# A change to a kernel

A Trainium2 kernel in raw Bass. Each change is traced through the code before it is run; then its result is given, and at the end why.

## The inputs

From the reference program:

~~~python
kernel_name = 'mk_conv_seq_d2_conv_nhwc512_r4_d6e3ec'
~~~

The reference program's inputs, by name, type and shape:

~~~text
x: float32 [8, 32, 32, 128]
L0_conv_ln_scale: float32 [128]
L0_conv_ln_bias: float32 [128]
L0_conv_w_qkv: float32 [128, 384]
L0_conv_b_qkv: float32 [384]
L0_conv_w_out: float32 [128, 128]
L0_conv_b_out: float32 [128]
L1_conv_Win: float32 [128, 128]
L1_conv_b_in: float32 [128]
L1_conv_Wq: float32 [128, 128]
L1_conv_Wk: float32 [128, 128]
L1_conv_Wv: float32 [128, 128]
L1_conv_g1: float32 [128]
L1_conv_be1: float32 [128]
L1_conv_g2: float32 [128]
L1_conv_be2: float32 [128]
L1_conv_Wf1: float32 [128, 256]
L1_conv_bf1: float32 [256]
L1_conv_Wf2: float32 [256, 128]
L1_conv_bf2: float32 [128]
L1_conv_Wout: float32 [128, 128]
L1_conv_bout: float32 [128]
~~~

## The kernel

This version passes the check below. Parts that the changes do not touch are left out, as marked.

~~~python
import concourse.bass as bass
from concourse import mybir
from contextlib import ExitStack
P = 128
IMAGES, SIDE, C = 8, 32, 128
T = SIDE * SIDE
TILES = T // P
HALF = 512
HEADS, HD = 8, 16
PAIRS = HEADS // 2
PARTS = 3
ROWS1 = PARTS * 2 * HD
# ... lines 13 to 19 left out
SCALE = HD ** -0.5
SAFE_SQUARES = 60 / SCALE * 2 / 1.02
LN0_EPS, LN1_EPS = 1e-6, 1e-3
# ... lines 23 to 39 stand in the diff
def two_layers(nc, x, ln_scale, ln_bias, w_qkv, b_qkv, w_out, b_out, Win, b_in, Wq, Wk, Wv, g1, be1, g2, be2,
               Wf1, bf1, Wf2, bf2, Wout, bout, out):
# ... lines 42 to 48 left out
    with ExitStack() as ctx:
        def sb(name, shape, dt=fp32):
            return ctx.enter_context(nc.sbuf_tensor(name, shape, dt))
        def sem(name):
            return ctx.enter_context(nc.semaphore(name))
# ... lines 54 to 58 left out
        LNS, LNB, BQ, BK, G1, BE1, G2, BE2, BO, BF2 = (cols[:, i:i + 1] for i in (0, 1, 2, 3, 4, 5, 6, 7, 10, 11))
# ... lines 60 to 62 left out
        wow = sb("wow", [P, C])
# ... lines 64 to 66 left out
        ident = sb("ident", [P, P])
# ... lines 68 to 77 left out
        qh, ql, kh, kl = (sb(n, [P, T], f32r) for n in ("qh", "ql", "kh", "kl"))
        v_new = sb("v_new", [P, TILES, C])
        Qs = sb("Qs", [P, PAIRS, T], f32r)
        Ks = sb("Ks", [P, PAIRS, T], f32r)
# ... lines 82 to 89 stand in the diff
        pooled, pkv = sb("pooled", [P, POS]), sb("pkv", [POS, 2 * C])
        q1h, q1l = sb("q1h", [P, T], f32r), sb("q1l", [P, T], f32r)
        Q1s = sb("Q1s", [ROWS1 + 1, PAIRS, T], f32r)
# ... lines 93 to 97 left out
        rB, rsel, rcol = sb("rB", [POS, POS]), sb("rsel", [POS, POS]), sb("rcol", [POS, 1])
        rgt, rank, hot = sb("rgt", [POS, POS]), sb("rank", [POS, 1]), sb("hot", [POS, HEADS, TOPK])
# ... lines 100 to 107 stand in the diff
        A = ctx.enter_context(nc.psum_tensor("A", [P, HALF], fp32))
        BC = [ctx.enter_context(nc.psum_tensor(f"BC{i}", [P, HALF], fp32)) for i in range(2)]
        qkv_in, fold_in, weights_in = sem("qkv_in"), sem("fold_in"), sem("weights_in")
        first_filled = sem("first_filled")
        first_act, first_dve = sem("first_act"), sem("first_dve")
        first_steps = sem("first_steps")
        consts = sem("consts")
        vsetup = sem("vsetup")
        folded = sem("folded")
# ... lines 117 to 120 left out
        a_filled, a_drained = sem("a_filled"), sem("a_drained")
        b_filled = [sem("b_filled"), sem("c_filled")]
        b_drained = [sem("b_drained"), sem("c_drained")]
        ln0_ready, xn_ready, that_ready = sem("ln0_ready"), sem("xn_ready"), sem("that_ready")
        before_done = sem("before_done")
        att_done = sem("att_done")
        after_done = sem("after_done")
        squares_first, squares_ready = sem("squares_first"), sem("squares_ready")
        tokx_moved = sem("tokx_moved")
        means_ready = sem("means_ready")
        va_ready = sem("va_ready")
# ... lines 132 to 138 stand in the diff
        out_done = sem("out_done")
        sp_passed, pool_passed, pe_passed, dve_passed = sem("sp_passed"), sem("pool_passed"), sem("pe_passed"), sem("dve_passed")
        STACK_DMAS = 2 * (2 * PARTS + 1)
# ... lines 142 to 147 stand in the diff
            turns[1] += 1
            return turns[0] + turns[1]
        def half(t, h):
            return t[:, h * HALF:(h + 1) * HALF]
# ... lines 152 to 155 left out
        def wait_for_flag(eng, base):
# ... lines 157 to 162 left out
        def _(sp):
# ... lines 164 to 168 left out
            def stack(n, j, drained, q_turns, k_turns):
# ... lines 170 to 181 left out
                for a in range(2):
                    r = HD * (2 * j + a)
                    for part, k in enumerate((kh, kl, kh)):
                        d = 64 * a + HD * part
                        sp.dma_start(Ks[d:d + HD, j, :].bitcast(fp32), k[r:r + HD, :].bitcast(fp32)).then_inc(stack_in[j], 16)
            def row_maximum(n):
                sp.wait_ge(mneg_ready, n + 1)
                for h in range(HEADS):
                    r = 64 * (h % 2) + MROW
                    sp.dma_start(Qs[r:r + 1, h // 2, :].rearrange("o (t q) -> o t q", t=TILES).bitcast(fp32),
                                 mneg[h * TILES:(h + 1) * TILES, :].bitcast(fp32)).then_inc(mrow_in, 16)
            def stack1(n):
# ... lines 194 to 206 stand in the diff
                    sp.wait_ge(b_drained[h], (n + 1) * (AFTER // 2))
                    sp.dma_start(dst[:, 4 * h:4 * h + 4, :], tiles4(Y, h)).then_inc(out_done, 16)
# ... lines 209 to 229 left out
            for dst, src in ((wq1_s[:, :], Wq), (wkv1_s[:, 0:C], Wk), (wkv1_s[:, C:2 * C], Wv), (wf1_s[:, :], Wf1),
# ... lines 231 to 233 left out
                sp.dma_start(dst, src).then_inc(weights_in, 16)
            def image(n, base, first=False, last=False, load=True):
                wait_for_flag(sp, base)
                sp.sem_inc(sp_passed, 1)
                with sp.If(sp.value_load(flag[0:1, 0:1], min_val=0, max_val=HEADS) > 0):
# ... lines 239 to 251 stand in the diff
                if not last:
# ... lines 253 to 261 stand in the diff
        @block.gpsimd
        def _(pool):
            def wait(signal, value):
                pool.wait_ge(signal, value)
                pool.sem_inc(pool_passed, 1)
            def step(n, ins):
                ins.then_inc(consts, 1)
                pool.wait_ge(consts, n)
# ... lines 270 to 275 left out
            step(5, pool.affine_select(out=head_mask[:, :], in_=head_mask[:, :], compare_op=ALU.is_ge, fill=0.0,
                                       base=HD - 1, pattern=[[HD, HEADS]], channel_multiplier=-1))
# ... lines 278 to 297 left out
            def means_share(n):
                wait(fold_added, 3)
                wait(ln0_ready, n + 1)
                if not (isinstance(n, int) and n == 0):
                    wait(tokx_moved, n)
                for t in range(TILES):
                    ins = pool.tensor_scalar(tokx_new[:, t, :], win_sum[:, :], ln0[:, 0, t:t + 1], None, ALU.mult)
                ins.then_inc(means_ready, 1)
            def square(n, k_turn):
                wait(a_drained, k_turn)
                for i, part in enumerate((qh, kh)):
# ... lines 309 to 316 stand in the diff
            for j in range(PAIRS):
# ... lines 318 to 327 stand in the diff
                    wait(a_drained, base)
                pool.tensor_tensor(tokx[:, :, :], tokx_new[:, :, :], tok_bias[:, :].unsqueeze(1).to_broadcast([P, TILES, C]),
                                   ALU.add).then_inc(tokx_moved, 1)
                if not last:
                    normalise(xn, X, ln0, ln0_ready, n + 2, xn_ready)
                if not first:
                    q1_rest(n - 1)
                if not last:
                    square(n + 1, v_turn - V_TURN + KQ_TURN)
                    means_share(n + 1)
                    place_v(n + 1, 0, a_drained, v_turn)
                    place_v(n + 1, 1, a_drained, v_turn)
# ... lines 340 to 347 stand in the diff
            def b_turn(n, k):
                b, before = k % 2, n * (AFTER // 2) + k // 2
                if not (isinstance(before, int) and before == 0):
                    pe.wait_ge(b_drained[b], before)
                return BC[b], b_filled[b]
            def b_ready(n, k):
                pe.wait_ge(b_drained[k % 2], n * (AFTER // 2) + k // 2 + 1)
            def a_turn(turns):
                k = next_turn(turns)
                if not (isinstance(k, int) and k == 1):
                    pe.wait_ge(a_drained, k - 1)
            def before_tasks(n, turns, s):
                if s in AT_XN:
# ... lines 361 to 363 left out
                    for t in range(4):
                        mm = pe.transpose(A[:, t * P:(t + 1) * P], xn[:, 4 * h + t, :], ident[:, :])
# ... lines 366 to 407 left out
            def scores(n, s, c):
# ... lines 409 to 414 left out
                for a in range(2):
                    head = slice(64 * a, 64 * a + MROW + 1)
                    mm = pe.matmul(S[:, c, a * HALF:(a + 1) * HALF], Ks[head, j, kb * P:(kb + 1) * P],
                                   Qs[head, j, c * HALF:(c + 1) * HALF], start=True, stop=True)
                mm.then_inc(scores_ready, 1)
            def weighted(n, s):
                j, kb = s // TILES, s % TILES
                pe.wait_ge(probs_ready, 2 * STEPS * n + 2 * s + 2)
# ... lines 423 to 441 stand in the diff
                mm.then_inc(filled, 1)
            def by_token(bank, filled, pairs, h):
                for t in range(4):
                    c = (4 * h + t) * P
                    for i, (lhs, w) in enumerate(pairs):
# ... lines 447 to 537 stand in the diff
                                      start=(t == 0), stop=False)
                if s in AT_OUT:
                    h = AT_OUT.index(s)
                    for f in range(2):
                        pe.wait_ge(gelu_ready, 2 * n + 1 + f)
                        for t in range(4):
                            c = (4 * h + t) * P
                            mm = pe.matmul(BC[h][:, t * P:(t + 1) * P], hT[:, f, c:c + P], w2o[:, f, :],
# ... lines 546 to 587 left out
            def image(n, base, first=False, last=False):
                wait_for_flag(pe, base)
                pe.sem_inc(pe_passed, 1)
                with pe.If(pe.value_load(flag[0:1, 0:1], min_val=0, max_val=HEADS) > 0):
                    row_maxima(n)
                with pe.Else():
                    pe.sem_inc(max_filled, MAX_TILES)
                    pe.sem_inc(max_turned, 1)
                turns = [base, 0]
                for s in range(STEPS):
                    scores(n, s, 0)
                    scores(n, s, 1)
                    if s > 0:
# ... lines 601 to 629 stand in the diff
                k = next_turn(turns)
                act.wait_ge(a_filled, k)
            def drain_b(n, k):
                act.wait_ge(b_filled[k % 2], n * (AFTER // 2) + k // 2 + 1)
                return BC[k % 2], b_drained[k % 2]
            def exps(n, s, c):
                act.wait_ge(scores_ready, 2 * STEPS * n + 2 * s + c + 1)
# ... lines 637 to 639 left out
                act.activation(Pr[:, s % 2, c, :], S[:, c, :], ACT.Exp, scale=SCALE).then_inc(probs_ready, 1)
            def before_tasks(n, turns, s):
                if s in AT_XN:
                    h = AT_XN.index(s)
                    drain_a(turns)
                    act.activation(half(xhT, h), A[:, :], ACT.Copy)
                    act.activation(half(xnT, h), A[:, :], ACT.Identity, bias=LNB, scale=LNS).then_inc(a_drained, 1)
                for _ in range((AT_Q + AT_K + AT_V + AT_TOKX + AT_BOUND + (AT_FLAG,)).count(s)):
# ... lines 648 to 654 stand in the diff
                if s == AT_Q1:
# ... lines 656 to 678 stand in the diff
            act.activation(vecB[:, 0, :], ident[:, :], ACT.Identity, bias=BO, scale=0.0)
            act.activation(vecB[:, 1, :], ident[:, :], ACT.Identity, bias=BF2, scale=0.0).then_inc(fold_copied, 1)
            act.wait_ge(qkv_in, 16 * QKV_DMAS)
            for h in range(2):
                act.wait_ge(first_filled, 1 + h)
                act.activation(half(xnT, h), FIRST[6 + h][:, :], ACT.Identity, bias=LNB, scale=LNS)
                act.activation(half(xhT, h), FIRST[6 + h][:, :], ACT.Copy).then_inc(first_act, 1)
# ... lines 686 to 699 left out
            def image(n, base, first=False, last=False):
                turns = [base, 0]
# ... lines 702 to 709 stand in the diff
                        after_tasks(n - 1, s)
# ... lines 711 to 717 stand in the diff
        @block.vector
        def _(dve):
            def step(own, ins):
                ins.then_inc(own[0], 1)
                own[2] += 1
                dve.wait_ge(own[0], own[1] + own[2])
            def drain_a(turns):
                dve.wait_ge(a_filled, next_turn(turns))
            def drain_b(n, k):
                dve.wait_ge(b_filled[k % 2], n * (AFTER // 2) + k // 2 + 1)
                return BC[k % 2], b_drained[k % 2]
            def layer_norm(own, src, st, ln, eps, ready, deviation=False):
                for t in range(TILES):
                    ins = dve.bn_stats(st[:, t, :], src[:, t, :])
# ... lines 732 to 771 left out
            def before_tasks(n, turns, own, s):
# ... lines 773 to 800 left out
                if s == AT_FLAG:
                    dve.wait_ge(mrow_in, 16 * HEADS * n)
                    drain_a(turns)
                    dve.tensor_copy(flag[:, :], A[0:1, 0:1]).then_inc(a_drained, 1)
            def row_maxima(n):
                for t in range(TILES):
                    for h in range(HEADS):
                        k = t * HEADS + h
                        dve.wait_ge(max_filled, MAX_TILES * n + k + 1)
                        dve.tensor_reduce(mx[:, h * TILES + t:h * TILES + t + 1], S[:, k % 2, :], AX.X, ALU.max)\
# ... lines 811 to 830 stand in the diff
                dve.wait_ge(own[0], own[1] + own[2])
                for t in range(TILES):
                    ins = dve.tensor_scalar(that[:, t, :], src[:, t, :], ln1[:, 0, t:t + 1], ln1[:, 1, t:t + 1],
                                            ALU.subtract, ALU.mult)
# ... lines 835 to 861 stand in the diff
                            ins = dve.tensor_scalar(K1s[rows1, :, a, :], part[rows1, :, :].bitcast(fp32),
                                                    pair_mask[rows1, a:a + 1], None, ALU.mult)
                        return ins
                    low = slice(2 * HD, 4 * HD)
                    step(own, dve.tensor_copy(k1h[:, :, :], keys))
# ... lines 867 to 894 stand in the diff
                    step(own, dve.scalar_tensor_tensor(out=rsel[:, :], in0=rB[:, :], scalar=rcol[:, 0:1], in1=below[:, :],
                                                      op0=ALU.is_equal, op1=ALU.mult))
                    step(own, dve.tensor_tensor(rgt[:, :], rgt[:, :], rsel[:, :], ALU.add))
                    step(own, dve.tensor_reduce(rank[:, :], rgt[:, :], AX.X, ALU.add))
                    dve.tensor_scalar(hot[:, :, :], iota_f[:, :].unsqueeze(1).to_broadcast([POS, HEADS, TOPK]),
# ... lines 900 to 915 stand in the diff
                                          m2[:, G * h:G * h + G].unsqueeze(2).to_broadcast([P, G, TOPK]),
                                          ALU.subtract).then_inc(drained, 1)
                if s == AT_E2:
                    for h in range(2):
                        g = slice(G * h, G * h + G)
                        dve.wait_ge(e2_exp, 2 * n + 1 + h)
                        step(own, dve.tensor_reduce(den2[:, g], E2[:, g, :], AX.X, ALU.add))
                        step(own, dve.reciprocal(m2[:, g], den2[:, g]))
                        dve.tensor_tensor(E2[:, g, :], E2[:, g, :], m2[:, g].unsqueeze(2).to_broadcast([P, G, TOPK]),
# ... lines 925 to 945 stand in the diff
            dve.memset(ones_row[:, :], 1.0)
            dve.memset(ones_col[:, :], 1.0)
# ... lines 948 to 957 left out
            for t in range(TILES):
                ins = dve.tensor_scalar(xn[:, t, :], X[:, t, :], ln0[:, 0, t:t + 1], ln0[:, 1, t:t + 1], ALU.subtract, ALU.mult)
# ... lines 960 to 989 left out
            def image(n, base, first=False, last=False):
                wait_for_flag(dve, base)
                dve.sem_inc(dve_passed, 1)
                with dve.If(dve.value_load(flag[0:1, 0:1], min_val=0, max_val=HEADS) > 0):
                    row_maxima(n)
                with dve.Else():
                    dve.sem_inc(max_drained, MAX_TILES)
                    dve.sem_inc(mneg_ready, 1)
# ... lines 998 to 1013 stand in the diff
                        after_tasks(n - 1, own_a, s)
                assert last or own_b[2] == BEFORE_STEPS
                assert first or own_a[2] == AFTER_STEPS
# ... lines 1017 to 1027 stand in the diff
_INS = ['x', 'L0_conv_ln_scale', 'L0_conv_ln_bias', 'L0_conv_w_qkv', 'L0_conv_b_qkv', 'L0_conv_w_out', 'L0_conv_b_out',
        'L1_conv_Win', 'L1_conv_b_in', 'L1_conv_Wq', 'L1_conv_Wk', 'L1_conv_Wv', 'L1_conv_g1', 'L1_conv_be1',
# ... lines 1030 to 1050 left out
~~~

## The check

Each version is built for the chip and then run in the instruction-level simulator with its race detector on. The run must end, and the outputs must be finite and agree with the reference within bounds. A version can fail by a data race, a semaphore race, a deadlock, NaN or inf, wrong values, a read of memory that it has not written, or a refusal by the build. The simulator fills memory that was never written with NaN and refuses most reads of bytes that still belong to an earlier tile.

## Change 1, to the kernel above

~~~diff
--- before.py
+++ after.py
@@ -23,17 +23,16 @@
 RSQRT_MAGIC = float(0x5F3759DF)
 AT_LN0, AT_XN, AT_Q, AT_K, AT_V, AT_TOKX = 2, (8, 10), (11, 12), (13, 14), (15, 16), (18, 19)
 AT_BOUND, AT_FLAG = (20, 21, 24, 26), 27
-AT_AT, AT_TOK, AT_T, AT_Q1, AT_PK, AT_SC, AT_RT, AT_RB = 2, 4, 7, 7, 9, (11, 12, 13, 14), 15, 16
+AT_TOK, AT_T, AT_Q1, AT_PK, AT_SC, AT_RT, AT_RB = 4, 7, 7, 9, (11, 12, 13, 14), 15, 16
 AT_SEL, AT_S2, AT_E2, AT_PT, AT_TOK2, AT_TT2, AT_T2 = 17, 18, 18, 20, 21, 23, 27
 AT_FF, AT_GELU, AT_OUT = (28, 29), 29, (30, 31)
 WARM = {AT_TOK: 4, AT_T: 28, AT_PK: 8, AT_SC[0]: 36, AT_SEL: 8, AT_PT: 16, AT_T2: 22, AT_OUT[0]: 8}
 WAKE = 24
-BEFORE = 15
-AFTER = 38
-TURNS_0 = PAIRS - 1 + BEFORE
-TURNS = PAIRS + BEFORE
-KQ_TURN = 6 + sum(TILES * j + 1 <= AT_K[1] for j in range(1, PAIRS))
-V_TURN = 8 + sum(TILES * j + 1 <= AT_V[1] for j in range(1, PAIRS))
+K_TOK, K_T, K_Q1, K_PK, K_PV, K_SC, K_RT, K_RB, K_SELK, K_SELV = 0, 2, 4, 6, 7, 8, 16, 17, 18, 19
+K_S2, K_PT, K_TOK2, K_TT2, K_T2, K_FF, K_OUT = 20, 22, 24, 26, 28, 30, 34
+TURNS = 15
+AFTER = 36
+KQ_TURN, V_TURN = 6, 8
 BEFORE_STEPS = 21
 AFTER_STEPS = 45
 FIRST_STEPS = 17
@@ -82,8 +81,8 @@
         Va = sb("Va", [P, TILES, HEADS, 32])
         Pr = sb("Pr", [P, 2, 2, T])
         mx, mneg = sb("mx", [P, HEADS * TILES]), sb("mneg", [HEADS * TILES, P], f32r)
-        Ot, rden = sb("Ot", [P, HALF]), sb("rden", [P, 16])
-        attn = sb("attn", [P, TILES, C])
+        OT, On, rden = sb("OT", [P, 16, 32]), sb("On", [P, 2, HALF]), sb("rden", [P, 16])
+        attnT = sb("attnT", [P, T])
         tok, tT, q1T = sb("tok", [P, TILES, C]), sb("tT", [P, T]), sb("q1T", [P, T])
         hT = sb("hT", [P, 2, T])
         st1, ln1 = sb("st1", [P, TILES, 6]), sb("ln1", [P, 8, TILES])
@@ -100,8 +99,8 @@
         bd_k, bd_v = sb("bd_k", [P, HEADS, TOPK]), sb("bd_v", [P, HEADS, HD])
         m2, den2 = sb("m2", [P, TILES * HEADS]), sb("den2", [P, TILES * HEADS])
         E2, Y = sb("E2", [P, TILES * HEADS, TOPK]), sb("Y", [P, TILES, C])
-        that, attnT = hT[:, 0, :].rearrange("p (t c) -> p t c", t=TILES), hT[:, 1, :]
-        E2T, tok2T, tok2 = attnT, q1T, E2[:, :, :].rearrange("p (t g) k -> p t (g k)", t=TILES)
+        that, E2T = hT[:, 0, :].rearrange("p (t c) -> p t c", t=TILES), hT[:, 1, :]
+        tok2T, tok2 = q1T, E2[:, :, :].rearrange("p (t g) k -> p t (g k)", t=TILES)
         k_ones = Y[0:1, :, :].rearrange("o t c -> o (t c)")
         S = ctx.enter_context(nc.psum_tensor("S", [P, 2, T], fp32))
         O = ctx.enter_context(nc.psum_tensor("O", [P, HALF], fp32))
@@ -132,7 +131,8 @@
         stack_in = [sem(f"stack_in{j}") for j in range(PAIRS)]
         mrow_in = sem("mrow_in")
         max_filled, max_drained, mneg_ready, max_turned = sem("max_filled"), sem("max_drained"), sem("mneg_ready"), sem("max_turned")
-        scores_ready, probs_ready, pv_done, o_copied = sem("scores_ready"), sem("probs_ready"), sem("pv_done"), sem("o_copied")
+        scores_ready, probs_ready, pv_done = sem("scores_ready"), sem("probs_ready"), sem("pv_done")
+        o_turned, on_ready, attn_in = sem("o_turned"), sem("on_ready"), sem("attn_in")
         e2_exp, e2_ready, gelu_ready = sem("e2_exp"), sem("e2_ready"), sem("gelu_ready")
         q1l_ready, q1_stacked = sem("q1l_ready"), sem("q1_stacked")
         pooled_ready, hot_ready = sem("pooled_ready"), sem("hot_ready")
@@ -142,6 +142,7 @@
         MAX_TILES = HEADS * TILES
         QKV_DMAS, FOLD_DMAS, WEIGHT_DMAS = 6, 8, 10 + PARTS
         STACK1_DMAS = PAIRS * PARTS
+        ATTN_DMAS = 4
         FIRST_FLAG, FIRST_DVE = 11, 13
         FIRST = [A, O, BC[0], BC[1], S[:, 0, 0:HALF], S[:, 0, HALF:T], S[:, 1, 0:HALF], S[:, 1, HALF:T]]
         def next_turn(turns):
@@ -194,13 +195,22 @@
                 for part, q in enumerate((q1h, q1h, q1l)):
                     if part == 0:
                         for h in range(2):
-                            sp.wait_ge(b_drained[h], n * (AFTER // 2) + 4)
+                            sp.wait_ge(b_drained[h], n * (AFTER // 2) + K_Q1 // 2 + 1)
                     if part == 2:
                         sp.wait_ge(q1l_ready, n + 1)
                     for j in range(PAIRS):
                         r = 2 * HD * j
                         sp.dma_start(Q1s[2 * HD * part:2 * HD * (part + 1), j, :].bitcast(fp32), q[r:r + 2 * HD, :].bitcast(fp32))\
                             .then_inc(q1_stacked, 16)
+            def attn_out(n, j):
+                if j == 0 and not (isinstance(n, int) and n == 0):
+                    for h in range(2):
+                        sp.wait_ge(b_drained[h], (n - 1) * (AFTER // 2) + 1)
+                sp.wait_ge(on_ready, PAIRS * n + j + 1)
+                for a in range(2):
+                    for c in range(2):
+                        r, d = 32 * (2 * a + c), HD * (2 * j + a)
+                        sp.dma_start(attnT[d:d + HD, c * HALF:(c + 1) * HALF], On[r:r + HD, j % 2, :]).then_inc(attn_in, 16)
             def store(n):
                 dst = out_v[n] if isinstance(n, int) else out_v[bass.ds(n, 1)].rearrange("o p t c -> (o p) t c")
                 for h in range(2):
@@ -239,13 +249,16 @@
                     row_maximum(n)
                 with sp.Else():
                     sp.sem_inc(mrow_in, 16 * HEADS)
-                k_turn = base + (0 if first else 1) + KQ_TURN
+                k_turn = base + KQ_TURN
+                if not first:
+                    attn_out(n - 1, PAIRS - 1)
                 if load and not last:
                     load_x(n + 2)
                 if not first:
                     stack1(n - 1)
-                if not last:
-                    for j in range(PAIRS - 1):
+                for j in range(PAIRS - 1):
+                    attn_out(n, j)
+                    if not last:
                         stack(n + 1, j, a_drained, k_turn - 2, k_turn)
                 if not first:
                     store(n - 1)
@@ -253,9 +266,10 @@
                     stack(n + 1, PAIRS - 1, a_drained, k_turn - 2, k_turn)
             image(0, 0, first=True)
             with sp.Fori(1, IMAGES - 2) as n:
-                image(n, TURNS_0 + (n - 1) * TURNS)
-            image(IMAGES - 2, TURNS_0 + (IMAGES - 3) * TURNS, load=False)
-            image(IMAGES - 1, TURNS_0 + (IMAGES - 2) * TURNS, last=True)
+                image(n, n * TURNS)
+            image(IMAGES - 2, (IMAGES - 2) * TURNS, load=False)
+            image(IMAGES - 1, (IMAGES - 1) * TURNS, last=True)
+            attn_out(IMAGES - 1, PAIRS - 1)
             stack1(IMAGES - 1)
             store(IMAGES - 1)
             sp.wait_ge(out_done, 2 * 16 * IMAGES)
@@ -309,8 +323,8 @@
                     ins = pool.tensor_tensor(squares[:, i, :], part[:, :].bitcast(fp32), part[:, :].bitcast(fp32), ALU.mult)
                 ins.then_inc(squares_ready, 1)
             def q1_rest(n):
-                wait(b_drained[0], n * (AFTER // 2) + 4)
-                wait(b_drained[1], n * (AFTER // 2) + 4)
+                wait(b_drained[0], n * (AFTER // 2) + K_Q1 // 2 + 1)
+                wait(b_drained[1], n * (AFTER // 2) + K_Q1 // 2 + 1)
                 if not (isinstance(n, int) and n == 0):
                     wait(q1_stacked, 16 * STACK1_DMAS * n)
                 pool.tensor_tensor(q1l[:, :], q1T[:, :], q1h[:, :].bitcast(fp32), ALU.subtract).then_inc(q1l_ready, 1)
@@ -318,10 +332,10 @@
                 place_v(0, j, first_dve, 6)
             means_share(0)
             def image(n, base, first=False, last=False):
-                v_turn = base + (0 if first else 1) + V_TURN
+                v_turn = base + V_TURN
                 if not first:
                     place_v(n, PAIRS - 1, a_drained, base)
-                    wait(b_drained[1], (n - 1) * (AFTER // 2) + 2)
+                    wait(b_drained[1], (n - 1) * (AFTER // 2) + K_TOK // 2 + 1)
                 if first:
                     wait(first_dve, FIRST_DVE)
                 else:
@@ -340,8 +354,8 @@
                     place_v(n + 1, 2, a_drained, v_turn)
             image(0, 0, first=True)
             with pool.Fori(1, IMAGES - 1) as n:
-                image(n, TURNS_0 + (n - 1) * TURNS)
-            image(IMAGES - 1, TURNS_0 + (IMAGES - 2) * TURNS, last=True)
+                image(n, n * TURNS)
+            image(IMAGES - 1, (IMAGES - 1) * TURNS, last=True)
             q1_rest(IMAGES - 1)
         @block.tensor
         def _(pe):
@@ -423,19 +437,13 @@
                 if kb == 0:
                     pe.wait_ge(va_ready, PAIRS * n + j + 1)
                     if not (isinstance(n, int) and n == 0 and j == 0):
-                        pe.wait_ge(o_copied, PAIRS * n + j)
+                        pe.wait_ge(o_turned, PAIRS * n + j)
                 for a in range(2):
                     for c in range(2):
                         r = 32 * (2 * a + c)
                         mm = pe.matmul(O[r:r + 32, :], Va[:, kb, 2 * j + a, :], Pr[:, s % 2, c, a * HALF:(a + 1) * HALF],
                                        start=(kb == 0), stop=(kb == TILES - 1))
                 mm.then_inc(pv_done, 1)
-            def turn_o(n, j, turns):
-                pe.wait_ge(o_copied, PAIRS * n + j + 1)
-                a_turn(turns)
-                for t in range(4):
-                    mm = pe.transpose(A[:, t * P:(t + 1) * P], Ot[:, t * P:(t + 1) * P], ident[:, :])
-                mm.then_inc(a_filled, 1)
             def turn4(bank, filled, src, h):
                 for t in range(4):
                     mm = pe.transpose(bank[:, t * P:(t + 1) * P], src[:, 4 * h + t, :], ident[:, :])
@@ -447,91 +455,87 @@
                         mm = pe.matmul(bank[:, t * P:(t + 1) * P], lhs[:, c:c + P], w, start=(i == 0),
                                        stop=(i == len(pairs) - 1))
                 mm.then_inc(filled, 1)
-            def after_tasks(n, s, attn_turn):
-                if s == AT_AT:
-                    pe.wait_ge(a_drained, attn_turn)
-                    for h in range(2):
-                        turn4(*b_turn(n, h), attn, h)
+            def after_tasks(n, s):
                 if s == AT_TOK:
-                    for h in range(2):
-                        b_ready(n, h)
-                        by_token(*b_turn(n, 2 + h), [(attnT, wow[:, :])], h)
+                    pe.wait_ge(attn_in, 16 * ATTN_DMAS * PAIRS * (n + 1))
+                    for h in range(2):
+                        by_token(*b_turn(n, K_TOK + h), [(attnT, wow[:, :])], h)
                 if s == AT_T:
                     for h in range(2):
                         pe.wait_ge(that_ready, 4 * n + 1 + h)
-                        turn4(*b_turn(n, 4 + h), that, h)
+                        turn4(*b_turn(n, K_T + h), that, h)
                 if s == AT_Q1:
                     for h in range(2):
-                        b_ready(n, 4 + h)
-                        bank, filled = b_turn(n, 6 + h)
+                        b_ready(n, K_T + h)
+                        bank, filled = b_turn(n, K_Q1 + h)
                         pe.matmul(bank[:, :], wq1_s[:, :], half(tT, h), start=True, stop=True).then_inc(filled, 1)
                 if s == AT_PK:
                     pe.wait_ge(pooled_ready, 2 * n + 2)
-                    bank, filled = b_turn(n, 8)
+                    bank, filled = b_turn(n, K_PK)
                     for j in range(PAIRS):
                         mm = pe.matmul(bank[0:ROWS1, j * POS:(j + 1) * POS], wk3[:, j, :, :].rearrange("p a b -> p (a b)"),
                                        pooled[:, :], start=True, stop=True)
                     mm.then_inc(filled, 1)
-                    bank, filled = b_turn(n, 9)
+                    bank, filled = b_turn(n, K_PV)
                     pe.matmul(bank[0:POS, 0:2 * C], pooled[:, :], wkv1_s[:, :], start=True, stop=True).then_inc(filled, 1)
                 for j in range(PAIRS):
                     if s != AT_SC[j]:
                         continue
                     if j == 0:
-                        b_ready(n, 8)
+                        b_ready(n, K_PK)
                         pe.wait_ge(q1_stacked, 16 * STACK1_DMAS * (n + 1))
                     for h in range(2):
-                        bank, filled = b_turn(n, 10 + 2 * j + h)
+                        bank, filled = b_turn(n, K_SC + 2 * j + h)
                         pe.matmul(bank[:, :], K1s[:, j, :, :].rearrange("p a b -> p (a b)"), half(Q1s[0:ROWS1, j, :], h),
                                   start=True, stop=True).then_inc(filled, 1)
                 if s == AT_RT:
-                    b_ready(n, 17)
-                    bank, filled = b_turn(n, 18)
+                    b_ready(n, K_RT - 1)
+                    bank, filled = b_turn(n, K_RT)
                     pe.sem_inc(pe_passed, 1)
                     pe.transpose(bank[0:1, 0:P], r1[:, :], ident[:, :]).then_inc(filled, 1)
                 if s == AT_RB:
-                    b_ready(n, 18)
-                    bank, filled = b_turn(n, 19)
+                    b_ready(n, K_RT)
+                    bank, filled = b_turn(n, K_RB)
                     pe.matmul(bank[0:POS, 0:POS], ones_row[:, :], red[:, :], start=True, stop=True).then_inc(filled, 1)
                 if s == AT_SEL:
                     pe.wait_ge(hot_ready, n + 1)
-                    bank, filled = b_turn(n, 20)
+                    bank, filled = b_turn(n, K_SELK)
                     pe.matmul(bank[:, 0:TOPK], pkv[:, 0:C], hot[:, 0, :], start=True, stop=True).then_inc(filled, 1)
-                    bank, filled = b_turn(n, 21)
+                    bank, filled = b_turn(n, K_SELV)
                     pe.matmul(bank[:, 0:C], hot[:, :, :].rearrange("p a b -> p (a b)"), pkv[:, C:2 * C],
                               start=True, stop=True).then_inc(filled, 1)
                 if s == AT_S2:
-                    b_ready(n, 6)
-                    b_ready(n, 7)
-                    b_ready(n, 20)
-                    for h in range(2):
-                        by_token(*b_turn(n, 22 + h), [(q1T, bd_k[:, :, :].rearrange("p a b -> p (a b)"))], h)
+                    b_ready(n, K_Q1)
+                    b_ready(n, K_Q1 + 1)
+                    b_ready(n, K_SELK)
+                    for h in range(2):
+                        by_token(*b_turn(n, K_S2 + h), [(q1T, bd_k[:, :, :].rearrange("p a b -> p (a b)"))], h)
                 if s == AT_PT:
                     for h in range(2):
                         pe.wait_ge(e2_ready, 2 * n + 1 + h)
-                        turn4(*b_turn(n, 24 + h), E2[:, :, :].rearrange("p (t h) k -> p t (h k)", t=TILES), h)
+                        turn4(*b_turn(n, K_PT + h), E2[:, :, :].rearrange("p (t h) k -> p t (h k)", t=TILES), h)
                 if s == AT_TOK2:
                     for h in range(2):
-                        b_ready(n, 24 + h)
-                        by_token(*b_turn(n, 26 + h), [(E2T, bd_v[:, :, :].rearrange("p a b -> p (a b)"))], h)
+                        b_ready(n, K_PT + h)
+                        by_token(*b_turn(n, K_TOK2 + h), [(E2T, bd_v[:, :, :].rearrange("p a b -> p (a b)"))], h)
                 if s == AT_TT2:
                     for h in range(2):
-                        b_ready(n, 26 + h)
-                        turn4(*b_turn(n, 28 + h), tok2, h)
+                        b_ready(n, K_TOK2 + h)
+                        turn4(*b_turn(n, K_TT2 + h), tok2, h)
                 if s == AT_T2:
                     for h in range(2):
                         pe.wait_ge(that_ready, 4 * n + 3 + h)
-                        turn4(*b_turn(n, 30 + h), that, h)
+                        turn4(*b_turn(n, K_T2 + h), that, h)
                 if s in AT_FF:
                     f = AT_FF.index(s)
                     for h in range(2):
-                        b_ready(n, 30 + h)
-                        bank, filled = b_turn(n, 32 + 2 * f + h)
+                        b_ready(n, K_T2 + h)
+                        bank, filled = b_turn(n, K_FF + 2 * f + h)
                         pe.matmul(bank[:, :], wf1_s[:, f * C:(f + 1) * C], half(tT, h), start=True, stop=True)\
                             .then_inc(filled, 1)
                 if s == AT_GELU:
                     for h in range(2):
-                        bank, filled = b_turn(n, 36 + h)
+                        bank, filled = b_turn(n, K_OUT + h)
                         for t in range(4):
                             c = (4 * h + t) * P
                             pe.matmul(bank[:, t * P:(t + 1) * P], tok2T[:, c:c + P], wout_s[:, :],
@@ -601,29 +605,23 @@
                         weighted(n, s - 1)
                     elif not first:
                         weighted(n - 1, STEPS - 1)
-                    if s == 1 and not first:
-                        turn_o(n - 1, PAIRS - 1, turns)
-                    if s > 1 and s % TILES == 1:
-                        turn_o(n, s // TILES - 1, turns)
                     if not last:
                         before_tasks(n + 1, turns, s)
                     if not first:
-                        after_tasks(n - 1, s, base + 1)
+                        after_tasks(n - 1, s)
             image(0, 0, first=True)
             pe.wait_ge(weights_in, 16 * WEIGHT_DMAS)
             pe.wait_ge(first_dve, FIRST_DVE)
             with pe.Fori(1, IMAGES - 1) as n:
-                image(n, TURNS_0 + (n - 1) * TURNS)
-            base = TURNS_0 + (IMAGES - 2) * TURNS
-            image(IMAGES - 1, base, last=True)
+                image(n, n * TURNS)
+            image(IMAGES - 1, (IMAGES - 1) * TURNS, last=True)
             weighted(IMAGES - 1, STEPS - 1)
-            turn_o(IMAGES - 1, PAIRS - 1, [base + PAIRS, 0])
             for s in range(STEPS):
                 for _ in range(WARM.get(s, 0)):
                     for a in range(2):
                         head = slice(64 * a, 64 * a + MROW + 1)
                         pe.matmul(S[:, 0, a * HALF:(a + 1) * HALF], Ks[head, 0, 0:P], Qs[head, 0, 0:HALF], start=True, stop=True)
-                after_tasks(IMAGES - 1, s, base + PAIRS + 1)
+                after_tasks(IMAGES - 1, s)
         @block.scalar
         def _(act):
             def drain_a(turns):
@@ -648,7 +646,7 @@
                     next_turn(turns)
             def after_tasks(n, s):
                 if s in (AT_T, AT_T2):
-                    g, be, k0 = (G1, BE1, 4) if s == AT_T else (G2, BE2, 30)
+                    g, be, k0 = (G1, BE1, K_T) if s == AT_T else (G2, BE2, K_T2)
                     for h in range(2):
                         bank, drained = drain_b(n, k0 + h)
                         act.activation(half(tT, h), bank[:, :], ACT.Identity, bias=be, scale=g).then_inc(drained, 1)
@@ -656,23 +654,23 @@
                     if not (isinstance(n, int) and n == 0):
                         act.wait_ge(q1_stacked, 16 * STACK1_DMAS * n)
                     for h in range(2):
-                        bank, drained = drain_b(n, 6 + h)
+                        bank, drained = drain_b(n, K_Q1 + h)
                         act.activation(half(q1T, h), bank[:, :], ACT.Copy)
                         act.activation(half(q1h, h), bank[:, :], ACT.Copy).then_inc(drained, 1)
                 if s in (AT_PT, AT_TT2):
-                    dst, k0 = {AT_PT: (E2T, 24), AT_TT2: (tok2T, 28)}[s]
+                    dst, k0 = {AT_PT: (E2T, K_PT), AT_TT2: (tok2T, K_TT2)}[s]
                     for h in range(2):
                         bank, drained = drain_b(n, k0 + h)
                         act.activation(half(dst, h), bank[:, :], ACT.Copy).then_inc(drained, 1)
                 if s == AT_S2:
                     for h in range(2):
-                        act.wait_ge(b_drained[h], n * (AFTER // 2) + 12)
+                        act.wait_ge(b_drained[h], n * (AFTER // 2) + K_S2 // 2 + 1)
                         g = slice(TILES * HEADS // 2 * h, TILES * HEADS // 2 * (h + 1))
                         act.activation(E2[:, g, :], E2[:, g, :], ACT.Exp, scale=SCALE).then_inc(e2_exp, 1)
                 if s == AT_GELU:
                     for f in range(2):
                         for h in range(2):
-                            act.wait_ge(b_drained[h], n * (AFTER // 2) + 17 + f)
+                            act.wait_ge(b_drained[h], n * (AFTER // 2) + K_FF // 2 + 1 + f)
                         act.activation(hT[:, f, :], hT[:, f, :], ACT.Gelu).then_inc(gelu_ready, 1)
             act.wait_ge(fold_in, 16 * FOLD_DMAS)
             act.wait_ge(consts, 2)
@@ -702,8 +700,6 @@
                 for s in range(STEPS):
                     exps(n, s, 0)
                     exps(n, s, 1)
-                    if (s == 1 and not first) or (s > 1 and s % TILES == 1):
-                        next_turn(turns)
                     if not last:
                         before_tasks(n + 1, turns, s)
                     if not first:
@@ -711,7 +707,7 @@
             image(0, 0, first=True)
             act.wait_ge(weights_in, 16 * WEIGHT_DMAS)
             with act.Fori(1, IMAGES - 1) as n:
-                image(n, TURNS_0 + (n - 1) * TURNS)
+                image(n, n * TURNS)
             image(IMAGES - 1, 0, last=True)
             for s in range(STEPS):
                 after_tasks(IMAGES - 1, s)
@@ -811,20 +807,16 @@
                             .then_inc(max_drained, 1)
                 dve.wait_ge(max_turned, n + 1)
                 dve.tensor_scalar(mneg[:, :], S[0:MAX_TILES, 0, 0:P], -1.0, None, ALU.mult).then_inc(mneg_ready, 1)
-            def copy_o(n, j):
+            def divide_o(n, j, own):
                 dve.wait_ge(pv_done, STEPS * n + TILES * (j + 1))
-                dve.tensor_copy(Ot[:, :], O[:, :]).then_inc(o_copied, 1)
-            def divide_o(n, j, turns, own):
-                drain_a(turns)
-                o = A[:, :].rearrange("p (t a c e) -> p t a c e", t=4, a=2, c=2)
-                r = rden[:, :].rearrange("p (t a c) -> p t a c", t=4, a=2)
-                step(own, dve.reciprocal(rden[:, :].rearrange("p (u o) -> p u o", o=1),
-                                        A[:, :].rearrange("p (u e) -> p u e", e=32)[:, :, HD:HD + 1]))
-                for c in range(2):
-                    ins = dve.tensor_tensor(
-                        attn[:, 4 * c:4 * c + 4, 2 * HD * j:2 * HD * (j + 1)].rearrange("p t (a d) -> p t a d", a=2),
-                        o[:, :, :, c, 0:HD], r[:, :, :, c:c + 1].to_broadcast([P, 4, 2, HD]), ALU.mult)
-                ins.then_inc(a_drained, 1)
+                dve.transpose(OT[:, :, :].rearrange("p q e -> p (q e)"), O[:, :]).then_inc(o_turned, 1)
+                dve.wait_ge(o_turned, PAIRS * n + j + 1)
+                step(own, dve.reciprocal(rden[:, :].unsqueeze(2), OT[:, :, HD:HD + 1]))
+                step(own, dve.tensor_tensor(OT[:, :, 0:HD], OT[:, :, 0:HD], rden[:, :].unsqueeze(2).to_broadcast([P, 16, HD]),
+                                            ALU.mult))
+                if not (isinstance(n, int) and n == 0 and j < 2):
+                    dve.wait_ge(attn_in, 16 * ATTN_DMAS * (PAIRS * n + j - 1))
+                dve.transpose(On[:, j % 2, :], OT[:, :, :].rearrange("p q e -> p (q e)")).then_inc(on_ready, 1)
             def normal_form(own, src):
                 layer_norm(own, src, st1, ln1, LN1_EPS, after_done)
                 own[2] += 1
@@ -835,27 +827,23 @@
                     if t % 4 == 3:
                         ins.then_inc(that_ready, 1)
             def after_tasks(n, own, s):
-                if s == AT_AT:
-                    for h in range(2):
-                        bank, drained = drain_b(n, h)
-                        dve.tensor_copy(half(attnT, h), bank[:, :]).then_inc(drained, 1)
                 if s == AT_TOK:
                     dve.wait_ge(tokx_moved, n + 1)
                     for h in range(2):
-                        bank, drained = drain_b(n, 2 + h)
+                        bank, drained = drain_b(n, K_TOK + h)
                         dve.tensor_tensor(flat4(tok, h), bank[:, :], flat4(tokx, h), ALU.add).then_inc(drained, 1)
-                        dve.wait_ge(drained, n * (AFTER // 2) + 2)
+                        dve.wait_ge(drained, n * (AFTER // 2) + K_TOK // 2 + 1)
                     normal_form(own, tok)
                 if s == AT_T:
                     for h in range(2):
-                        dve.wait_ge(b_drained[h], n * (AFTER // 2) + 3)
+                        dve.wait_ge(b_drained[h], n * (AFTER // 2) + K_T // 2 + 1)
                         fields = pooled[:, POS // 2 * h:POS // 2 * (h + 1)]
                         step(own, dve.tensor_reduce(fields.rearrange("p (y x) -> p y x", x=GRID),
                                                     half(tT, h).rearrange("p (y a x b) -> p y x a b", y=GRID // 2, a=POOL, x=GRID),
                                                     AX.XY, ALU.add))
                         dve.tensor_scalar(fields, fields, 1.0 / POOL ** 2, None, ALU.mult).then_inc(pooled_ready, 1)
                 if s == AT_PK:
-                    bank, drained = drain_b(n, 8)
+                    bank, drained = drain_b(n, K_PK)
                     keys = bank[0:ROWS1, 0:PAIRS * POS].rearrange("p (j k) -> p j k", j=PAIRS)
                     def place(rows1, part):
                         for a in range(2):
@@ -867,28 +855,28 @@
                     dve.tensor_tensor(k1l[low, :, :], keys[low, :, :], k1h[low, :, :].bitcast(fp32), ALU.subtract)
                     step(own, place(slice(0, ROWS1), k1h))
                     place(low, k1l).then_inc(drained, 1)
-                    bank, drained = drain_b(n, 9)
+                    bank, drained = drain_b(n, K_PV)
                     dve.tensor_copy(pkv[:, :], bank[0:POS, 0:2 * C]).then_inc(drained, 1)
                 for j in range(PAIRS):
                     if s != AT_SC[j]:
                         continue
                     for h in range(2):
-                        k = 10 + 2 * j + h
+                        k = K_SC + 2 * j + h
                         bank, drained = drain_b(n, k)
                         ins = dve.tensor_reduce(r8[:, 2 * j + h:2 * j + h + 1], bank[:, :], AX.X, ALU.max)
-                        if k < 17:
+                        if k < K_RT - 1:
                             ins.then_inc(drained, 1)
                     if j == PAIRS - 1:
                         step(own, ins)
                         dve.tensor_reduce(r1[:, :], r8[:, :], AX.X, ALU.max).then_inc(b_drained[1], 1)
                 if s == AT_RT:
-                    bank, drained = drain_b(n, 18)
+                    bank, drained = drain_b(n, K_RT)
                     step(own, dve.tensor_copy(rrow[:, :], bank[0:1, 0:P]))
                     dve.tensor_tensor(red[:, :], rrow[:, 0:POS], rrow[:, POS:2 * POS], ALU.max).then_inc(drained, 1)
                 if s == AT_RB:
-                    bank, drained = drain_b(n, 19)
+                    bank, drained = drain_b(n, K_RB)
                     dve.tensor_copy(rB[:, :], bank[0:POS, 0:POS]).then_inc(drained, 1)
-                    dve.wait_ge(drained, n * (AFTER // 2) + 10)
+                    dve.wait_ge(drained, n * (AFTER // 2) + K_RB // 2 + 1)
                     step(own, dve.tensor_tensor(rsel[:, :], rB[:, :], ident[0:POS, 0:POS], ALU.mult))
                     step(own, dve.tensor_reduce(rcol[:, :], rsel[:, :], AX.X, ALU.add))
                     dve.tensor_scalar(rgt[:, :], rB[:, :], rcol[:, 0:1], None, ALU.is_gt)
@@ -900,16 +888,16 @@
                                       rank[:, 0:1], None, ALU.is_equal).then_inc(hot_ready, 1)
                 if s == AT_SEL:
                     mask = head_mask[:, :].unsqueeze(2)
-                    bank, drained = drain_b(n, 20)
+                    bank, drained = drain_b(n, K_SELK)
                     dve.tensor_tensor(bd_k[:, :, :], bank[:, 0:TOPK].unsqueeze(1).to_broadcast([P, HEADS, TOPK]),
                                       mask.to_broadcast([P, HEADS, TOPK]), ALU.mult).then_inc(drained, 1)
-                    bank, drained = drain_b(n, 21)
+                    bank, drained = drain_b(n, K_SELV)
                     dve.tensor_tensor(bd_v[:, :, :], bank[:, 0:C].rearrange("p (h d) -> p h d", h=HEADS),
                                       mask.to_broadcast([P, HEADS, HD]), ALU.mult).then_inc(drained, 1)
                 G = TILES * HEADS // 2
                 if s == AT_S2:
                     for h in range(2):
-                        bank, drained = drain_b(n, 22 + h)
+                        bank, drained = drain_b(n, K_S2 + h)
                         sc = bank[:, :].rearrange("p (g k) -> p g k", k=TOPK)
                         step(own, dve.tensor_reduce(m2[:, G * h:G * h + G], sc, AX.X, ALU.max))
                         dve.tensor_tensor(E2[:, G * h:G * h + G, :], sc,
@@ -925,21 +913,21 @@
                                           ALU.mult).then_inc(e2_ready, 1)
                 if s == AT_TOK2:
                     for h in range(2):
-                        bank, drained = drain_b(n, 26 + h)
+                        bank, drained = drain_b(n, K_TOK2 + h)
                         dve.tensor_tensor(flat4(tok2, h), bank[:, :], flat4(tok, h), ALU.add).then_inc(drained, 1)
-                        dve.wait_ge(drained, n * (AFTER // 2) + 14)
+                        dve.wait_ge(drained, n * (AFTER // 2) + K_TOK2 // 2 + 1)
                     normal_form(own, tok2)
                 if s in AT_FF:
                     f = AT_FF.index(s)
                     for h in range(2):
-                        bank, drained = drain_b(n, 32 + 2 * f + h)
+                        bank, drained = drain_b(n, K_FF + 2 * f + h)
                         dve.tensor_scalar(hT[:, f, h * HALF:(h + 1) * HALF], bank[:, :], cols[:, 8 + f:9 + f], None, ALU.add)\
                             .then_inc(drained, 1)
                 if s in AT_OUT:
                     h = AT_OUT.index(s)
                     if h == 0 and not (isinstance(n, int) and n == 0):
                         dve.wait_ge(out_done, 2 * 16 * n)
-                    bank, drained = drain_b(n, 36 + h)
+                    bank, drained = drain_b(n, K_OUT + h)
                     dve.tensor_tensor(tiles4(Y, h), bank[:, :].rearrange("p (t c) -> p t c", t=4),
                                       out_bias[:, :].unsqueeze(1).to_broadcast([P, 4, C]), ALU.add).then_inc(drained, 1)
             dve.memset(all_ones[:, :], 1.0)
@@ -998,16 +986,12 @@
                 turns = [base, 0]
                 own_b = [before_done, n * BEFORE_STEPS, 0]
                 own_a = [after_done, (n - 1) * AFTER_STEPS if not first else 0, 0]
-                own_o = [att_done, n * PAIRS - (0 if first else 1), 0]
+                own_o = [att_done, 2 * (n * PAIRS - (0 if first else 1)), 0]
                 for s in range(STEPS):
                     if s == 0 and not first:
-                        copy_o(n - 1, PAIRS - 1)
+                        divide_o(n - 1, PAIRS - 1, own_o)
                     if s > 0 and s % TILES == 0:
-                        copy_o(n, s // TILES - 1)
-                    if s == 1 and not first:
-                        divide_o(n - 1, PAIRS - 1, turns, own_o)
-                    if s > 1 and s % TILES == 1:
-                        divide_o(n, s // TILES - 1, turns, own_o)
+                        divide_o(n, s // TILES - 1, own_o)
                     if not last:
                         before_tasks(n + 1, turns, own_b, s)
                     if not first:
@@ -1017,11 +1001,9 @@
             image(0, 0, first=True)
             dve.wait_ge(weights_in, 16 * WEIGHT_DMAS)
             with dve.Fori(1, IMAGES - 1) as n:
-                image(n, TURNS_0 + (n - 1) * TURNS)
-            base = TURNS_0 + (IMAGES - 2) * TURNS
-            image(IMAGES - 1, base, last=True)
-            copy_o(IMAGES - 1, PAIRS - 1)
-            divide_o(IMAGES - 1, PAIRS - 1, [base + PAIRS, 0], [att_done, IMAGES * PAIRS - 1, 0])
+                image(n, n * TURNS)
+            image(IMAGES - 1, (IMAGES - 1) * TURNS, last=True)
+            divide_o(IMAGES - 1, PAIRS - 1, [att_done, 2 * (IMAGES * PAIRS - 1), 0])
             own = [after_done, (IMAGES - 1) * AFTER_STEPS, 0]
             for s in range(STEPS):
                 after_tasks(IMAGES - 1, own, s)
~~~

### Trace

1. The hunks, in order.
- Constants: `K_*` names are added, `TURNS = 15`, `AFTER = 36`, `KQ_TURN, V_TURN = 6, 8`.
- SBUF: `Ot` and `attn` go; `OT`, two-slot `On` and a real `attnT` come. `E2T` keeps `hT[:, 1, :]`.
- Semaphores: `o_copied` becomes `o_turned`, and `on_ready` and `attn_in` are added, with `ATTN_DMAS = 4`.
- SP: `attn_out` sends four DMAs per pair and is placed around `stack`, `stack1` and `load_x`.
- Pool: new turn bases and b-counts.
- PE: `turn_o` and the AT_AT turn go. AT_TOK waits on `attn_in`, and all `BC` turns are renumbered.
- ACT: the same renumbering; the skipped A turns go.
- DVE: `divide_o` is now transpose, reciprocal, multiply, transpose. `own_o` counts two steps per call.

2. Do the A turns still add up? `before_tasks` has 2 XN, 2 Q, 2 K, 2 V, 2 TOKX, 4 BOUND and 1 FLAG, which is 15. Q and K end at turn 6 and V at 8. Image 0 uses 1 to 15 and image 1 starts at base 15. PE, ACT and DVE all lost their pair turns together, so the count agrees with `n * TURNS`.

3. Do the b turns keep their parity? TOK 0,1; T 2,3; Q1 4,5; PK 6; PV 7; SC 8 to 15; RT 16; RB 17; SELK 18; SELV 19; S2 20; PT 22; TOK2 24; TT2 26; T2 28; FF 30 to 33; OUT 34,35. That makes 36, or 18 per bank. RB lands on bank 1 with count 17//2+1 = 9. The last SC turn is 15, whose drain is the explicit `b_drained[1]`. GELU waits 16 and 17 match FF turns 30 to 33. The numbering holds.

4. Does the new layout give the right values? O rows are 32*(2a+c)+e and its columns are the 512 queries. The skill's VectorE page says its transpose works in 32x32 blocks, so `OT[32q+i, b, e] = O[32q+e, 32b+i]`. The denominator is at e = 16, and `OT[:, :, HD:HD + 1]` matches `rden.unsqueeze(2)`, both [128,16,1]. The second transpose restores rows e. The DMA takes 16 rows from `r = 32 * (2 * a + c)` to `d = HD * (2 * j + a)`, columns c*512 on. The old `attn` used the same channel 32j+16a+d. The values agree; DVE may read PSUM, and both outputs are fp32 in SBUF.

5. Are the DVE's own dependencies covered? The DVE waits for `o_turned` before reading OT, and each of the next two ops is a `step`. Image 0 makes 3 calls, 6 steps; image 1 starts at 2*(4-1) = 6 and ends at 14, and image 7 starts at 54. The tail starts at 2*31 = 62. PE rewrites O only after `o_turned >= 4n + j`, which follows the transpose that read O. The next write of OT comes after the earlier final transpose on the same in-order queue, with later awaited DVE steps between them. The counts close.

6. Is `attnT` safe against its reader? `attn_out(n, 0)` waits both `b_drained` to `18(n-1)+1`, the drain of image n-1's TOK turn, so PE has finished reading. PE reads after `attn_in >= 256(n+1)`. When that wait is made for image n, the next group needs pair 0 of image n+1, divided at step 8, while the wait is at step 4 of that image. No later group can add to it, so that wait means all sixteen DMAs.

7. Can SP and DVE block each other? In image n SP sends group (n-1,3), made at DVE step 0. Then come stack1 at about 7, group (n,0) at 8, stack after turn 6, group (n,1) at 16, group (n,2) at 24, and the store at 31. DVE at (n,2) needs only group (n,0), already past on SP. DVE at (n-1,3) needs group (n-1,1), sent in the previous image. No cycle appears in the printed lines. Stack lines 170 to 181 are left out, but they are unchanged and so cannot name `attn_in`.

8. Who guards the two slots of `On`? The line is `dve.wait_ge(attn_in, 16 * ATTN_DMAS * (PAIRS * n + j - 1))`. Number the groups i = 4n+j, with 64 increments each. The call for i waits for 64(i-1), meant as groups 0 to i-2 landed.
- n=0, j=0 and 1: no wait, fresh slots.
- n=0, j=2: waits for 64, meaning group 0, the reader of slot 0.

Can group 1 already be adding then? SP issues group 1 on `on_ready >= 2`, which DVE gives at step 16 with no wait on `attn_in`. SP waits for no completion of group 0. So at step 24 up to 128 increments may be under way.

9. Does queue order rescue this? All eight DMAs go out on SP. The skill's DMA page says completion is not FIFO per issuing engine, and warns that two DMAs in flight sharing one semaphore let a later one's early increments fill the count. Early increments of group 1 can help make up the 64, while the fourth DMA of group 0 may still read `On[:, 0, :]`. The DVE transpose would then overwrite that slot.

10. Does any other chain prove group 0 landed first? PE's full wait comes only at step 4 of the next image. The `stack_in[j]` completions waited for by then belong to DMAs issued before group 0, and `pv_done` and `on_ready` carry nothing from the DMAs.
- Middle trip, n=3: j=0 waits 64*11 and j=1 waits 64*12, both already covered by PE's wait and the TOK drain at step 4. j=2 waits 64*13 with groups 12 and 13 both possibly in flight.
- j=3 waits 64*14 with groups 13 and 14 open.
- The tail repeats this, waiting 64*30 with groups 29 and 30 open.

The wait can therefore be met by different sets of increments, in every image.

11. Do the other shared DMA semaphores have that form? `out_done` is waited in full before Y is rewritten, so the next store cannot add early. `q1_stacked` is waited in full before q1h. `stack_in` is one per pair. `attn_in` alone is waited at a partial count with a later group open that nothing orders after the counted ones.

12. Space: out go 2+4 KiB, in come 2+4+4 KiB, a net 4 KiB per partition. The total cannot be formed since allocations are left out.

13. Weighing: arithmetic, turn numbers and the progress of the queues hold. The one fault is the partial wait on `attn_in`, open structurally first at n=0, j=2. Real timing would usually hide it, eight steps apart, so values would probably be right; a detector that considers ordering should report the wait as ambiguous. The data race on `On` follows from the same hole, but the semaphore is met first. The forecast is a semaphore race.

Verdict before the run: it fails with a semaphore race (chance of passing: 27 in 100).

### Result

The version failed with a semaphore race.

~~~text
SemaphoreRace: DVE (I-6393) waits for semaphore $146 attn_in >= 64, which can be met by SP (I-183) (incremented it to 16), SP (I-184) (incremented it to 32), SP (I-185) (incremented it to 48), SP (I-186) (incremented it to 64) and also by SP (I-205) (incremented it to 80), SP (I-206) (incremented it to 96), SP (I-207) (incremented it to 112), SP (I-208) (incremented it to 128): on hardware the wait may pass after either.
~~~

## Trying a fix

Steps 8 to 10 found it. DVE (I-6393) is `divide_o(0, 2)` waiting for 64; SP (I-183) to (I-186) are group 0's DMAs, and (I-205) to (I-208), reaching 128, are group 1's. Each slot of `On` needs its own semaphore, counted per slot.

~~~diff
--- before.py
+++ after.py
@@ -133,5 +133,6 @@
         max_filled, max_drained, mneg_ready, max_turned = sem("max_filled"), sem("max_drained"), sem("mneg_ready"), sem("max_turned")
         scores_ready, probs_ready, pv_done = sem("scores_ready"), sem("probs_ready"), sem("pv_done")
-        o_turned, on_ready, attn_in = sem("o_turned"), sem("on_ready"), sem("attn_in")
+        o_turned, on_ready = sem("o_turned"), sem("on_ready")
+        attn_in = [sem(f"attn_in{i}") for i in range(2)]
         e2_exp, e2_ready, gelu_ready = sem("e2_exp"), sem("e2_ready"), sem("gelu_ready")
         q1l_ready, q1_stacked = sem("q1l_ready"), sem("q1_stacked")
@@ -211,5 +212,5 @@
                     for c in range(2):
                         r, d = 32 * (2 * a + c), HD * (2 * j + a)
-                        sp.dma_start(attnT[d:d + HD, c * HALF:(c + 1) * HALF], On[r:r + HD, j % 2, :]).then_inc(attn_in, 16)
+                        sp.dma_start(attnT[d:d + HD, c * HALF:(c + 1) * HALF], On[r:r + HD, j % 2, :]).then_inc(attn_in[j % 2], 16)
             def store(n):
                 dst = out_v[n] if isinstance(n, int) else out_v[bass.ds(n, 1)].rearrange("o p t c -> (o p) t c")
@@ -458,5 +459,6 @@
             def after_tasks(n, s):
                 if s == AT_TOK:
-                    pe.wait_ge(attn_in, 16 * ATTN_DMAS * PAIRS * (n + 1))
+                    for i in range(2):
+                        pe.wait_ge(attn_in[i], 16 * ATTN_DMAS * (PAIRS // 2) * (n + 1))
                     for h in range(2):
                         by_token(*b_turn(n, K_TOK + h), [(attnT, wow[:, :])], h)
@@ -816,5 +818,5 @@
                                             ALU.mult))
                 if not (isinstance(n, int) and n == 0 and j < 2):
-                    dve.wait_ge(attn_in, 16 * ATTN_DMAS * (PAIRS * n + j - 1))
+                    dve.wait_ge(attn_in[j % 2], 16 * ATTN_DMAS * ((PAIRS // 2) * n + j // 2))
                 dve.transpose(On[:, j % 2, :], OT[:, :, :].rearrange("p q e -> p (q e)")).then_inc(on_ready, 1)
             def normal_form(own, src):
~~~

Before group 4n+j the slot's semaphore has seen 2n + j//2 groups, and the next one is issued only after `on_ready`, behind the DVE wait. The wait is then for a full count. PE waits for 128(n+1) on both, still sixteen DMAs per image. One semaphore is added and no SBUF. The remaining risk is a second fault in the renumbered turns or the new transposes that the early stop hid. Chance of passing: 82 in 100.

The patched version passed the check.

The run confirms that splitting `attn_in` by slot removes the reported race and that nothing else the check looks for was hidden behind it; the patched version was not run on a chip. The patch cures the fault and gives up nothing of the change: `On` keeps two slots, and one slot's DMAs may still be under way while the other is refilled. No printed line shows another place to mend.

## Why change 1 failed

The rule, drawn from the message and a skill page, is that a wait on DMA increments must not be reachable by more than one set of them, where the uncounted ones can add before that wait and nothing orders them after the ones that it counts. Before the change DVE wrote `attn` itself, with no DMA between.

A chip is exposed as well. The Trainium skill's page "DMA: Bandwidth & Descriptors" reports stale data from two DMAs in flight sharing a semaphore. Here the transpose could overwrite an `On` slot still being read.

The trace in hindsight. The forecast of a semaphore race was right. Steps 8 to 10 decided it, and they hold. The result settles which fault is met first, as step 13 ranked it. It does not show the overwrite of `On`, which step 13 derived as a consequence; the patched version closes that same hole. Step 7 rests partly on left-out `stack` lines, and step 12's space total could not be formed; the patched version, with the same buffers, built and ran to the end.

To carry over. When a change adds a two-slot buffer drained by DMAs, check each wait that frees a slot: if the other slot's DMAs can add to the same semaphore before that wait, and nothing orders their increments after the ones that the wait counts, its threshold does not identify the slot that has been read.
